# A change to a kernel

A Trainium2 kernel in raw Bass. Each change is traced through the code before it is run; then its result is given, and at the end why.

## The inputs

The reference program's inputs, by name, type and shape:

~~~text
L0_attn_x: float32 [4, 1024, 128]
L0_attn_Wqkv: float32 [128, 384]
L0_attn_Wo: float32 [128, 128]
L0_attn_conv_w: float32 [128, 7]
L0_ffn_gate_W: float32 [128, 8]
L0_ffn_W1: float32 [8, 128, 64]
L0_ffn_b1: float32 [8, 64]
L0_ffn_W2: float32 [8, 64, 128]
L0_ffn_b2: float32 [8, 128]
L0_ffn_Ws1: float32 [128, 64]
L0_ffn_bs1: float32 [64]
L0_ffn_Ws2: float32 [64, 128]
L0_ffn_bs2: float32 [128]
L0_ffn_route_scale: float32 []
~~~

## The kernel

This version passes the check below. Parts that the changes do not touch are left out, as marked.

~~~python
from contextlib import ExitStack
import numpy as np
import concourse.bass as bass
from concourse import mybir
F32 = mybir.dt.float32
BF16 = mybir.dt.bfloat16
ALU = mybir.AluOpType
ACT = mybir.ActivationFunctionType
AX_X = mybir.AxisListType.X
P = 128
HEADS = 8
HD = P // HEADS
TAPS = 7
EXPERTS = 8
HID = 64
T = 1024
NT = T // P
HALF = 512
TPH = HALF // P
EPS = 1e-5
BIG = 3.0e38
PRE = 512
VPRE = 64
LOW = -1
TERMS = [128, 512, 256, 0, 1, 2, 4, 8, 16, 32, 64, LOW]
NM = len(TERMS)
M_LOW = TERMS.index(LOW)
M_128 = TERMS.index(128)
M_TILES = TERMS.index(512)
M_SHIFT = TERMS.index(1)
SHIFTS = TERMS[M_SHIFT:M_LOW]
NV = M_LOW
# ... lines 33 to 38 stand in the diff
N_PSA_FULL, N_PSA_FREE = 16, 14
PSA_V_TOK, PSA_FK_TOK, PSA_SCORES, PSA_SCORES_T, PSA_X, PSA_K, PSA_Q, PSA_V = range(8)
PSA_AHEAD = 2 * 4
N_PRODUCTS = (4, 6, 8)
N_SOFTMAX_STEPS = 5
N_CONV_STEPS = 2 * TAPS - 1
N_FRONT = 3
N_HIDDEN = 4
X3, C4, LOGITS = range(N_FRONT)
N_GATE_STEPS = 24
def upto(b, per_batch, n):
    return b * per_batch + n
def filled(b, use, half):
    return upto(b, N_PSA_FULL, PSA_AHEAD + 2 * use + half + 1)
def psF_bank(u, use):
    return upto(u, N_FRONT + N_HIDDEN, use) % 2
def freed(b, use, half):
    return upto(b, N_PSA_FREE, PSA_AHEAD + 2 * (use - (use > PSA_SCORES_T)) + half + 1)
class Chain:
    def __init__(self, sem, per_batch):
        self.sem, self.per_batch = sem, per_batch
    def start(self, eng, b):
        self.eng, self.b, self.n = eng, b, 0
    def __call__(self, ins):
        self.n += 1
        ins.then_inc(self.sem, 1)
        self.eng.wait_ge(self.sem, upto(self.b, self.per_batch, self.n))
    def done(self):
        assert self.n == self.per_batch, (self.n, self.per_batch)
def block_kernel(nc, x, Wqkv, Wo, conv_w, gate_W, W1, b1, W2, b2, Ws1, bs1, Ws2, bs2, route_scale, out):
    B = x.shape[0]
    x_tok = x.rearrange("b (j p) c -> b p j c", p=P)
    out_tok = out.rearrange("b (j p) c -> b p j c", p=P)
    with ExitStack() as ctx:
# ... lines 73 to 76 left out
        def sem(name):
            return ctx.enter_context(nc.semaphore(name))
        ctx.enter_context(nc.allow_non_contiguous_dma(reason="small bias vectors"))
        ident = sb("ident", [P, P])
# ... lines 81 to 95 left out
        bs1c = sb("bs1c", [P, 1])
# ... lines 97 to 147 left out
        gT = sb("gT", [24, HALF], BF16)
        hid = sb("hid", [P, CH, T])
        y_out = sb("y_out", [P, NT, P])
        psA = psum("psA", [P, 2, HALF])
        psG = psum("psG", [P, 2, HALF])
        psH = psum("psH", [P, HALF])
        psY = psum("psY", [P, HALF])
        psF = psum("psF", [P, 2, HALF])
        wqkv_ld, conv_ld, wo_ld, ffn_ld = sem("wqkv_ld"), sem("conv_ld"), sem("wo_ld"), sem("ffn_ld")
        x_in_ld, x_res_ld, out_stored = sem("x_in_ld"), sem("x_res_ld"), [sem(f"out_stored{h}") for h in range(2)]
        pool_set, zeros_set, consts_ready = sem("pool_set"), sem("zeros_set"), sem("consts_ready")
        ident_ready = sem("ident_ready")
        w_zeroed, w_means, w_centred = sem("w_zeroed"), sem("w_means"), sem("w_centred")
        stats1 = sem("stats1")
        bn_done = sem("bn_done")
        ln1_ready, ln2_ready, ln3_ready, ln4_ready = sem("ln1_ready"), sem("ln2_ready"), sem("ln3_ready"), sem("ln4_ready")
        ln1_step, ln2_step, ln3_step, ln4_step = sem("ln1_step"), sem("ln2_step"), sem("ln3_step"), sem("ln4_step")
        xn_ready, xn_kept = sem("xn_ready"), sem("xn_kept")
        psA_full, psA_free, scores_read = sem("psA_full"), sem("psA_free"), sem("scores_read")
        k_feat, q_feat = sem("k_feat"), sem("q_feat")
        fk_ready, fq_ready = sem("fk_ready"), sem("fq_ready")
        kv_summed, kv_ready = sem("kv_summed"), sem("kv_ready")
        prod_ready, group_summed = sem("prod_ready"), sem("group_summed")
        logit_ready, prob_ready, softmax_step = sem("logit_ready"), sem("prob_ready"), sem("softmax_step")
        v_shifted, low_ready, low_used = sem("v_shifted"), sem("low_ready"), sem("low_used")
        pool_prod_ready = sem("pool_prod_ready")
        terms_ready, terms_summed = sem("terms_ready"), sem("terms_summed")
        conv_step, hT_ready, y_ready, yc_ready = sem("conv_step"), sem("hT_ready"), sem("y_ready"), sem("yc_ready")
        ss2_ready, x2_ready, ss3_ready, xn3_ready = sem("ss2_ready"), sem("x2_ready"), sem("ss3_ready"), sem("xn3_ready")
        front_full, front_free = sem("front_full"), sem("front_free")
        hidden_full, hidden_free = sem("hidden_full"), sem("hidden_free")
        gates_turned = sem("gates_turned")
        gate_spread, gated = sem("gate_spread"), sem("gated")
        gate_step, gT_ready, experts_summed = sem("gate_step"), sem("gT_ready"), sem("experts_summed")
        ss4_ready, out_ready = sem("ss4_ready"), sem("out_ready")
        softmax_chain = Chain(softmax_step, N_SOFTMAX_STEPS)
        conv_chain = Chain(conv_step, N_CONV_STEPS)
        def bank(tile):
            return tile // TPH, bass.ts(tile % TPH, P)
        def product(eng, s, q):
            off = TERMS[SLOTS * q + s]
            t0 = HALF if off == 512 else 0
            return eng.tensor_tensor(prods[:, QUADS * (s % 2) + q, t0:T], qT[:, t0:T],
                                     kT[:, PRE - off + t0:PRE - off + T], ALU.mult)
        def x2_of(u):
            return x2[:] if u < 2 * B - 2 else qexp[:].rearrange("p (j c) -> p j c", c=P)
        def front(u, use):
            if u < 2 * B - 2:
# ... lines 196 to 202 stand in the diff
            return psA[:, u % 2, :]
        block = ctx.enter_context(nc.Block())
        @block.sync
        def _(sp):
            sp.dma_start(x_in[:], x_tok[0]).then_inc(x_in_ld, 16)
            sp.dma_start(wqkv[:], Wqkv).then_inc(wqkv_ld, 16)
            sp.dma_start(cw[:], conv_w).then_inc(conv_ld, 16)
            sp.dma_start(wo[:], Wo).then_inc(wo_ld, 16)
            sp.dma_start(x_res[:], x_tok[0]).then_inc(x_res_ld, 16)
            sp.wait_ge(w_zeroed, 2)
            sp.dma_start(w1[:, 0:EXPERTS * HID].rearrange("d (e h) -> d e h", e=EXPERTS),
                         W1.rearrange("e d h -> d e h")).then_inc(ffn_ld, 16)
            sp.dma_start(w1[:, 4 * P:4 * P + EXPERTS], gate_W).then_inc(ffn_ld, 16)
            sp.dma_start(w1[:, 4 * P + HID:5 * P], Ws1).then_inc(ffn_ld, 16)
            sp.dma_start(w2[:, 0:4, :], W2.rearrange("(c e) h n -> (e h) c n", e=2)).then_inc(ffn_ld, 16)
            for part in range(3):
                sp.dma_start(w2[8 * part:8 * part + 8, 4, :], b2).then_inc(ffn_ld, 16)
            sp.dma_start(w2[24:25, 4, :], bs2.rearrange("(a n) -> a n", a=1)).then_inc(ffn_ld, 16)
            sp.dma_start(w2[HID:P, 4, :], Ws2).then_inc(ffn_ld, 16)
            sp.dma_start(b1c[:], b1.rearrange("(c e) h -> (e h) c", e=2)).then_inc(ffn_ld, 16)
            sp.dma_start(bs1c[HID:P, :], bs1.rearrange("(h a) -> h a", a=1)).then_inc(ffn_ld, 16)
            sp.dma_start(rscale[:], route_scale.rearrange("(a n) -> a n", a=1).to_broadcast([P, 1])).then_inc(ffn_ld, 16)
            def load_next(b):
                sp.wait_ge(xn_ready, upto(b, NT, NT))
                sp.dma_start(x_in[:], x_tok[b + 1]).then_inc(x_in_ld, 16)
            def load_residual(b):
                sp.wait_ge(x2_ready, upto(b, NT, 0))
                sp.dma_start(x_res[:], x_tok[b]).then_inc(x_res_ld, 16)
            def shift_v(b):
                sp.wait_ge(psA_free, freed(b, PSA_V_TOK, 1))
                for n, off in enumerate(SHIFTS):
                    sp.dma_start(v_shift[off:P, n], v_tok[0:P - off]).then_inc(v_shifted, 16)
                    sp.dma_start(v_shift[0:off, n, 1:NT], v_tok[P - off:P, 0:NT - 1]).then_inc(v_shifted, 16)
            def store(u):
                sp.wait_ge(out_ready, upto(u, TPH, TPH))
                tiles = slice(u % 2 * TPH, (u % 2 + 1) * TPH)
                sp.dma_start(out_tok[u // 2][:, tiles], y_out[:, tiles]).then_inc(out_stored[u % 2], 16)
            for b in range(B + 1):
                if b < B - 1:
                    load_next(b)
                if b < B:
# ... lines 244 to 246 left out
                if 1 <= b < B:
# ... lines 248 to 250 left out
            store(2 * B - 1)
            for half in range(2):
                sp.wait_ge(out_stored[half], upto(B, N_DMA, 0))
        N_FFN_LD = 16 * 12
        @block.gpsimd
        def _(pool):
            nc.gpsimd.memset(neg_half[:], -0.5)
            nc.gpsimd.memset(ident[:], 0.0)
# ... lines 259 to 264 left out
            nc.gpsimd.affine_select(out=ident[:], in_=ident[:], compare_op=ALU.not_equal, fill=1.0, base=0,
# ... lines 266 to 282 left out
            def more_constants():
                for m, off in enumerate(TERMS):
# ... lines 285 to 290 left out
                for n, off in enumerate(SHIFTS):
# ... lines 292 to 294 left out
                for part in range(3):
                    v = gate_sel[:].rearrange("r c (a n) -> r c a n", a=2)
                    nc.gpsimd.affine_select(out=v, in_=v, compare_op=ALU.not_equal, fill=1.0, base=-EXPERTS * part,
                                            pattern=[[-2, 4], [-1, 2], [0, HID]],
# ... lines 299 to 332 left out
            def conv_taps(b, shifts):
                for shift in shifts:
                    conv_chain(nc.gpsimd.tensor_scalar(tapT[:], vT[:, VPRE - shift:VPRE - shift + T],
                                                       cw[:, TAPS - 1 - shift:TAPS - shift], 0.0,
                                                       ALU.mult, ALU.add))
                    conv_chain(nc.gpsimd.tensor_tensor(convT[:], convT[:], tapT[:], ALU.add))
            def ln2(u):
                pool.wait_ge(ss2_ready, u + 1)
                cols = slice(u % 2 * TPH, (u % 2 + 1) * TPH)
                rstd_of(var2, ss2[:, cols], 1.0 / P, rstd2, ln2_step, u + 1, cols).then_inc(ln2_ready, 1)
            def ln3(u):
                pool.wait_ge(ss3_ready, u + 1)
                cols = slice(u % 2 * TPH, (u % 2 + 1) * TPH)
                rstd_of(var3, ss3[:, cols], 1.0 / P, rstd3, ln3_step, upto(u, 2, 1), cols).then_inc(ln3_step, 1)
                pool.wait_ge(ln3_step, upto(u, 2, 2))
                nc.gpsimd.tensor_tensor(nmr3[:, cols], neg_mean[:, u // 2 % 3, cols], rstd3[:, cols],
                                        ALU.mult).then_inc(ln3_ready, 1)
            def ln4(u):
                pool.wait_ge(ss4_ready, u + 1)
                cols = slice(u % 2 * TPH, (u % 2 + 1) * TPH)
                rstd_of(var4, ss4[:, cols], 1.0 / P, rstd4, ln4_step, u + 1, cols).then_inc(ln4_ready, 1)
            ln1(0)
            constants()
            more_constants()
            products(0, (1,))
            for b in range(B + 1):
                attn, ffn, more = b < B, b >= 1, b < B - 1
# ... lines 360 to 369 stand in the diff
                    ln3(u1)
                if attn:
                    conv_start(b)
                    conv_taps(b, range(1, TAPS))
                    conv_chain.done()
                if ffn and attn:
                    ln4(u0)
                if attn:
                    ln2(2 * b)
                if more:
                    products(b + 1, (1,))
                if attn:
                    ln3(2 * b)
                if not attn:
                    ln3(u1)
                    ln4(u0 - 1)
                    ln4(u0)
                    ln4(u1)
        @block.scalar
        def _(act):
            def copy(dst, src):
                return nc.scalar.activation(dst, src, ACT.Copy)
# ... lines 392 to 402 stand in the diff
                act.wait_ge(yc_ready, upto(b, 2, 0))
                copy(xn_res[:], xn[:]).then_inc(xn_kept, 1)
            def evacuate_x(b):
                for half in range(2):
                    evacuate(b - 1, PSA_X, half, xnT[:, bass.ts(half, HALF)])
            def evacuate_k(b):
                for half in range(2):
                    evacuate(b - 1, PSA_K, half, kT[:, PRE + half * HALF:PRE + (half + 1) * HALF])
            def evacuate_q(b):
                for half in range(2):
                    evacuate(b - 1, PSA_Q, half, qT[:, bass.ts(half, HALF)])
            def evacuate_v(b):
                act.wait_ge(conv_step, upto(b, N_CONV_STEPS, 0))
                for half in range(2):
                    evacuate(b - 1, PSA_V, half, vT[:, VPRE + half * HALF:VPRE + (half + 1) * HALF])
            def features(b):
                act.wait_ge(psA_free, freed(b - 1, PSA_Q, 1))
                nc.scalar.activation(kexp[:], kT[:, PRE:PRE + T], ACT.Exp)
                nc.scalar.activation(fkT[:], kT[:, PRE:PRE + T], ACT.Relu).then_inc(k_feat, 1)
                nc.scalar.activation(qexp[:], qT[:], ACT.Exp)
                act.wait_ge(low_used, b)
                nc.scalar.activation(fqT[:], qT[:], ACT.Relu).then_inc(q_feat, 1)
            def token_major_v(b):
                act.wait_ge(terms_ready, upto(b, NT, 0))
                for half in range(2):
                    evacuate(b, PSA_V_TOK, half, v_tok[:, half * TPH:(half + 1) * TPH, :].rearrange("p j c -> p (j c)"))
            def token_major_fk(b):
                for half in range(2):
                    evacuate(b, PSA_FK_TOK, half, fk_tok[:, half * TPH:(half + 1) * TPH, :].rearrange("p j c -> p (j c)"))
            def scores(b):
                for half in range(2):
                    evacuate(b, PSA_SCORES, half, scoresT[:, bass.ts(half, HALF)])
# ... lines 435 to 437 left out
            def unit_tiles(u):
                return range(u % 2 * TPH, (u % 2 + 1) * TPH)
            def half_cols(u):
                return bass.ts(u % 2, HALF)
            def norm2(u):
                act.wait_ge(yc_ready, u + 1)
                for j in unit_tiles(u):
                    last = nc.scalar.activation(squares[:, j, :], yc[:, j, :], ACT.Square, accum_out=ss2[:, j:j + 1])
                last.then_inc(ss2_ready, 1)
            def norm3_squares(u):
                for n, j in enumerate(unit_tiles(u)):
                    act.wait_ge(x2_ready, upto(u, TPH, n + 1))
                    last = nc.scalar.activation(squares[:, j, :], x2_of(u)[:, j, :], ACT.Square,
                                                bias=neg_mean[:, u // 2 % 3, j:j + 1], accum_out=ss3[:, j:j + 1])
                last.then_inc(ss3_ready, 1)
            def normalise3(u):
                act.wait_ge(ln3_ready, u + 1)
                for j in unit_tiles(u):
                    last = nc.scalar.activation(xn3[:, j, :], x2_of(u)[:, j, :], ACT.Identity, bias=nmr3[:, j:j + 1],
                                                scale=rstd3[:, j:j + 1])
                last.then_inc(xn3_ready, 1)
            def evacuate_x3(u):
                act.wait_ge(front_full, upto(u, N_FRONT, 1))
                copy(x3T[:, half_cols(u)], front(u, X3)).then_inc(front_free, 1)
            def gate_logits(u):
                act.wait_ge(front_full, upto(u, N_FRONT, 2))
                copy(gate_shared[:, half_cols(u)], front(u, C4)).then_inc(front_free, 1)
                act.wait_ge(front_full, upto(u, N_FRONT, 3))
                if u:
                    act.wait_ge(gate_step, upto(u - 1, N_GATE_STEPS, 1))
                nc.scalar.activation(gexp[:], front(u, LOGITS)[:, 0:TPH * EXPERTS].rearrange("p (j e) -> p j e", e=EXPERTS),
                                     ACT.Exp, scale=-1.0).then_inc(front_free, 1)
            def hidden(u, chunks):
                if u == 0:
                    act.wait_ge(ffn_ld, N_FFN_LD)
                for c in chunks:
                    act.wait_ge(hidden_full, upto(u, N_HIDDEN, c + 1))
                    nc.scalar.activation(hid[:, c, half_cols(u)], hidden_bank(u, c), ACT.Gelu,
                                         bias=b1c[:, c:c + 1]).then_inc(hidden_free, 1)
            def shared_hidden(u):
                nc.scalar.activation(hid[HID:P, 4, half_cols(u)], gate_shared[HID:P, half_cols(u)], ACT.Gelu,
                                     bias=bs1c[HID:P, :])
            def gates_expert_major(u):
                act.wait_ge(gates_turned, u + 1)
                parts = psG[0:24, 1, :].bitcast(BF16)[:, 0:HALF]
                copy(gT[:], parts).then_inc(gT_ready, 1)
                copy(hid[0:24, 4, half_cols(u)], parts).then_inc(gT_ready, 1)
            def norm4(u):
                act.wait_ge(experts_summed, u + 1)
                y = outputs(u)
                for n, j in enumerate(unit_tiles(u)):
                    last = nc.scalar.activation(squares4[:, j, :], y[:, bass.ts(n, P)], ACT.Square, accum_out=ss4[:, j:j + 1])
                last.then_inc(ss4_ready, 1)
            normalise1(0)
            evacuate_x(0)
            evacuate_k(0)
            evacuate_q(0)
            features(0)
            evacuate_v(0)
            for b in range(B + 1):
                attn, ffn, more = b < B, b >= 1, b < B - 1
                u0, u1 = 2 * b - 2, 2 * b - 1
                if attn:
                    if b == 0:
                        token_major_v(b)
                    if b == 0:
                        token_major_fk(b)
                    if ffn:
                        evacuate_x3(u0)
                    if ffn:
                        gate_logits(u0)
                    keep_normed(b)
# ... lines 510 to 544 stand in the diff
                        norm2(2 * b + 1)
                        normalise3(2 * b)
                    if more:
                        evacuate_v(b + 1)
                    if more and b:
                        features(b + 1)
                    if more:
                        token_major_v(b + 1)
                        token_major_fk(b + 1)
                        norm3_squares(2 * b)
                        norm2(2 * b + 1)
                        normalise3(2 * b)
                        if ffn:
                            norm4(u1)
                else:
                    evacuate_x3(u0)
                    norm3_squares(u1)
                    gate_logits(u0)
                    normalise3(u1)
# ... lines 564 to 574 stand in the diff
                    norm4(u1)
        @block.vector
        def _(dve):
            nc.vector.memset(w1[:, 4 * P:5 * P], 0.0).then_inc(w_zeroed, 1)
            nc.vector.memset(w2[:, 4, :], 0.0).then_inc(w_zeroed, 1)
            nc.vector.memset(hid[0:32, 4, :], 1.0)
            nc.vector.memset(hid[32:HID, 4, :], 0.0)
            nc.vector.memset(ksum_sel[:], 0.0).then_inc(zeros_set, 1)
            def stats(b):
                dve.wait_ge(x_in_ld, upto(b, N_DMA, 16))
                for j in range(NT):
                    last = nc.vector.bn_stats(bn[:, j, :], x_in[:, j, :])
                last.then_inc(bn_done, 1)
                dve.wait_ge(bn_done, upto(b, 1, 1))
                for j in range(NT):
                    last = nc.vector.bn_aggr(mv[:, j, :], bn[:, j, :])
                last.then_inc(stats1, 1)
            def centre_weights():
                dve.wait_ge(consts_ready, 1)
                nc.vector.tensor_copy(identb[:], ident[:])
                dve.wait_ge(wo_ld, 16)
                nc.vector.tensor_reduce(row_mean[:, 0:1], wo[:], AX_X, ALU.add)
                dve.wait_ge(ffn_ld, N_FFN_LD)
                nc.vector.tensor_reduce(row_mean[:, 1:1 + CH], w2[:], AX_X, ALU.add).then_inc(w_means, 1)
                dve.wait_ge(w_means, 1)
                nc.vector.tensor_scalar(row_mean[:], row_mean[:], 1.0 / P, None, ALU.mult).then_inc(w_means, 1)
                dve.wait_ge(w_means, 2)
                nc.vector.tensor_scalar(wo[:], wo[:], row_mean[:, 0:1], None, ALU.subtract)
                nc.vector.tensor_tensor(w2[:], w2[:], row_mean[:, 1:1 + CH].unsqueeze(2).to_broadcast([P, CH, P]),
                                        ALU.subtract).then_inc(w_centred, 1)
# ... lines 605 to 612 left out
            def products(b, s, beside=lambda n: None):
# ... lines 614 to 618 left out
                for n, q in enumerate(mine):
# ... lines 620 to 653 left out
            def weigh_low(b):
                dve.wait_ge(low_ready, upto(b, 1, 1))
                for half, src in enumerate((psH, psY)):
                    tiles = slice(half * TPH, (half + 1) * TPH)
                    w = wgt[:, tiles, M_LOW, :].unsqueeze(3).to_broadcast([P, TPH, HEADS, HD])
                    ins = nc.vector.tensor_tensor(low_terms[:, tiles].rearrange("p j (h d) -> p j h d", d=HD),
# ... lines 660 to 682 left out
            def add_conv(b, half):
                dve.wait_ge(terms_summed, upto(b, NT, TPH * (half + 1)))
                dve.wait_ge(conv_step, upto(b, N_CONV_STEPS, N_CONV_STEPS))
                cols = bass.ts(half, HALF)
                nc.vector.tensor_tensor(hT[:, cols], psH[:], convT[:, cols], ALU.add).then_inc(hT_ready, 1)
            def add_normed(b, half):
                dve.wait_ge(y_ready, upto(b, 2, half + 1))
                dve.wait_ge(xn_kept, upto(b, 1, 1))
                tiles = slice(half * TPH, (half + 1) * TPH)
                nc.vector.tensor_tensor(yc[:, tiles, :], psY[:].rearrange("p (j c) -> p j c", c=P),
                                        xn_res[:, tiles, :], ALU.add).then_inc(yc_ready, 1)
            def residual(u, beside=lambda n: None):
# ... lines 695 to 697 left out
                if 0 < b < B - 1:
# ... lines 699 to 703 left out
            def gates(u, steps):
# ... lines 705 to 707 left out
                tt, ts, red = nc.vector.tensor_tensor, nc.vector.tensor_scalar, nc.vector.tensor_reduce
# ... lines 709 to 711 left out
                for n in steps:
                    if n == 0:
                        dve.wait_ge(front_free, upto(u, N_FRONT, 3))
                    if n or u:
                        dve.wait_ge(gate_step, upto(u, N_GATE_STEPS, n))
                    if n == 0:
                        ins = ts(den_, gexp[:], 1.0, None, ALU.add)
                    elif n == 1:
                        ins = rec(sig, den_)
                    elif n == 2:
                        ins = ts(score, sig, rscale[:], None, ALU.mult)
# ... lines 723 to 755 left out
                    elif n == 19:
                        if u:
                            dve.wait_ge(gates_turned, u)
# ... lines 759 to 768 left out
            def gate_hidden(u, chunks):
                cols = bass.ts(u % 2, HALF)
                for c in chunks:
                    dve.wait_ge(gate_spread, upto(u, 4, c + 1))
                    nc.vector.tensor_tensor(hid[:, c, cols], hid[:, c, cols], psG[:, c % 2, :],
                                            ALU.mult).then_inc(gated, 1)
            def finish(u):
# ... lines 776 to 778 left out
                for n in range(TPH):
                    j = u % 2 * TPH + n
                    y = outputs(u)[:, bass.ts(n, P)]
# ... lines 782 to 786 left out
            for b in range(B + 1):
                attn, ffn, more = b < B, b >= 1, b < B - 1
                u0, u1 = 2 * b - 2, 2 * b - 1
                if attn:
# ... lines 791 to 794 left out
                    if more:
# ... lines 796 to 799 left out
                    products(b, 1)
                def gate_step_of(u, first):
                    def beside(n):
                        if attn and ffn:
                            gates(u, (first + n,))
                    return beside
                if attn and b >= 2:
                    finish(u0 - 1)
                if ffn:
                    residual(u1, gate_step_of(u0, 0))
                if attn:
                    products(b, 2, gate_step_of(u0, 4))
                    linear_state(b, gate_step_of(u0, 6))
                    if b == 0:
                        dve.wait_ge(consts_ready, 2)
                    if ffn:
                        gates(u0, range(8, 24))
                    softmax_logits(b)
                    if ffn:
                        gate_hidden(u0, range(0, 4))
                    softmax_weights(b)
                    weigh_low(b)
                    for j in range(NT):
                        def two_gate_steps(n):
                            if ffn and j < TPH:
                                gates(u1, range(2 * (3 * j + n), 2 * (3 * j + n + 1)))
                        weigh(b, j, two_gate_steps)
                        if ffn:
                            if j == 3:
                                finish(u0)
                            if j in (5, 6):
                                gate_hidden(u1, range(2 * (j - 5), 2 * (j - 4)))
                        if j == TPH:
                            add_conv(b, 0)
                        if j == TPH + 1:
                            add_normed(b, 0)
                    residual(2 * b)
                    add_conv(b, 1)
                    if more:
                        key_features(b + 1)
                    add_normed(b, 1)
                else:
                    gates(u0, range(0, 24))
                    gates(u1, range(0, 24))
                    gate_hidden(u0, range(0, 4))
                    finish(u0 - 1)
                    gate_hidden(u1, range(0, 4))
                    finish(u0)
                    finish(u1)
        @block.tensor
        def _(pe):
            def claim_psA(b, use, half):
                if use == PSA_X:
                    if b >= 0:
                        pe.wait_ge(scores_read, upto(b, 2, half + 1))
                elif use == PSA_V_TOK:
                    pe.wait_ge(psA_free, freed(b - 1, PSA_V, half))
                else:
                    pe.wait_ge(psA_free, freed(b, use - 1, half))
            def turn(b, use, src, later_half=None):
                for j in range(NT):
                    h, cols = bank(j)
# ... lines 862 to 865 left out
                    ins = pe.transpose(psA[:, h, cols], src(j), ident[:])
                    if j % TPH == TPH - 1:
                        ins.then_inc(psA_full, 1)
            def project(b, use, part):
                for half in range(2):
                    claim_psA(b, use, half)
                    pe.matmul(psA[:, half, :], wqkv[:, bass.ts(part, P)], xnT[:, bass.ts(half, HALF)],
                              start=True, stop=True).then_inc(psA_full, 1)
            def turn_x(b):
                pe.wait_ge(xn_ready, upto(b, NT, TPH if b == 0 else NT))
                turn(b - 1, PSA_X, lambda j: xn[:, j, :], later_half=(xn_ready, NT) if b == 0 else None)
            def project_k(b):
                project(b - 1, PSA_K, 1)
# ... lines 879 to 884 left out
            def token_major_fk(b):
                pe.wait_ge(fk_ready, upto(b, 1, 1))
                turn(b, PSA_FK_TOK, lambda j: fkT[:, bass.ts(j, P)])
# ... lines 888 to 894 left out
            def sum_heads(b, s):
# ... lines 896 to 901 left out
                for half in range(2):
                    if s == 0:
                        claim_psA(b, PSA_SCORES, half)
                    cols = bass.ts(half, HALF)
# ... lines 906 to 918 left out
            def turn_scores(b):
                turn(b, PSA_SCORES_T, lambda j: scoresT[:, bass.ts(j, P)])
            def low(b):
# ... lines 922 to 924 left out
                for j in range(NT):
                    dst = (psY if j // TPH else psH)[:, bass.ts(j % TPH, P)]
                    ins = pe.matmul(dst, fqT[:, bass.ts(j, P)], kv[:], start=True, stop=True)
                ins.then_inc(low_ready, 1)
            def sum_terms(b, j):
# ... lines 930 to 934 left out
                dst = psH[:, bass.ts(j % TPH, P)]
                pe.matmul(dst, low_terms[:, j, :], ident[:], is_transpose=True, start=True, stop=False)
                live = [m for m in range(NV) if TERMS[m] < P or TERMS[m] // P <= j]
                for m in live:
                    ins = pe.matmul(dst, terms[:, j % TERM_BUFS, m, :], ident[:], is_transpose=True,
                                    start=False, stop=(m == live[-1]))
                ins.then_inc(terms_summed, 1)
            def output(b, half):
# ... lines 943 to 947 left out
                for j in range(TPH * half, TPH * (half + 1)):
                    ins = pe.matmul(psY[:, bass.ts(j % TPH, P)], hT[:, bass.ts(j, P)], wo[:], start=True, stop=True)
                ins.then_inc(y_ready, 1)
            def unit_tiles(u):
                return range(u % 2 * TPH, (u % 2 + 1) * TPH)
            def half_cols(u):
                return bass.ts(u % 2, HALF)
            def turn_x3(u):
                if u == 2 * B - 2:
                    pe.wait_ge(hT_ready, 2 * B)
                elif u == 2 * B - 1:
                    pe.wait_ge(front_free, upto(u, N_FRONT, 0))
# ... lines 960 to 962 left out
                for n, j in enumerate(unit_tiles(u)):
                    ins = pe.transpose(front(u, X3)[:, bass.ts(n, P)], xn3[:, j, :], ident[:])
                ins.then_inc(front_full, 1)
            def gate_logits(u):
                if u == 2 * B - 2:
                    pe.wait_ge(yc_ready, 2 * B)
                elif u < 2 * B - 2 and u:
                    pe.wait_ge(hidden_free, upto(u, N_HIDDEN, 0))
                pe.wait_ge(front_free, upto(u, N_FRONT, 1))
                pe.matmul(front(u, C4), w1[:, 4 * P:5 * P], x3T[:, half_cols(u)], start=True, stop=True).then_inc(front_full, 1)
            def turn_logits(u):
                pe.wait_ge(front_free, upto(u, N_FRONT, 2))
                for n, j in enumerate(unit_tiles(u)):
                    ins = pe.transpose(front(u, LOGITS)[:, bass.ts(n, EXPERTS)], gate_shared[0:EXPERTS, bass.ts(j, P)],
                                       ident[0:EXPERTS, 0:EXPERTS])
                ins.then_inc(front_full, 1)
            def hidden(u, chunks):
                for c in chunks:
                    if c >= 2 or u >= 2 * B - 2:
                        pe.wait_ge(hidden_free, upto(u, N_HIDDEN, c - 1))
                    else:
                        pe.wait_ge(front_free, upto(u, N_FRONT, c + 2))
                    pe.matmul(hidden_bank(u, c), w1[:, bass.ts(c, P)], x3T[:, half_cols(u)],
                              start=True, stop=True).then_inc(hidden_full, 1)
            def gates_expert_major(u):
                if u:
                    pe.wait_ge(gated, upto(u, 4, 0))
                pe.wait_ge(gate_step, upto(u, N_GATE_STEPS, N_GATE_STEPS))
                dst = psG[0:24, 1, :].bitcast(BF16)
                for n in range(TPH):
                    ins = pe.transpose(dst[:, bass.ts(n, P)], gparts[:, n].rearrange("p a e -> p (a e)"), identb[:])
                ins.then_inc(gates_turned, 1)
            def spread_gates(u, chunks):
                for c in chunks:
                    if c == 0 and u % 2 == 0 and 0 < u < 2 * B - 2:
                        pe.wait_ge(out_ready, upto(u, TPH, 0))
                    if c < 2:
                        pe.wait_ge(gT_ready, upto(u, 2, c + 1))
# ... lines 1001 to 1007 stand in the diff
                        pe.wait_ge(out_ready, upto(u - 1, TPH, 0))
                elif u % 2 == 0:
                    pe.wait_ge(low_used, u // 2 + 2)
                dst = outputs(u)
# ... lines 1012 to 1023 stand in the diff
            project_q(0)
            project_v(0)
            for b in range(B + 1):
                attn, ffn, more = b < B, b >= 1, b < B - 1
                u0, u1 = 2 * b - 2, 2 * b - 1
                if attn:
                    if b == 0:
                        token_major_v(b)
                        token_major_fk(b)
                        pe.wait_ge(consts_ready, 1)
                    sum_heads(b, 0)
                    if ffn:
                        turn_x3(u0)
                        gate_logits(u0)
                    linear_state(b, b == 0)
                    if ffn:
                        turn_logits(u0)
                    sum_heads(b, 1)
                    if ffn:
                        hidden(u0, range(0, 2))
                    sum_heads(b, 2)
                    if ffn:
# ... lines 1046 to 1063 stand in the diff
                    for j in range(NT):
                        if ffn:
                            if j == 2:
                                hidden(u1, range(2, 4))
                            if j == 4:
                                gates_expert_major(u1)
                            if j in (5, 6):
# ... lines 1071 to 1082 stand in the diff
                            output(b, 0)
                    output(b, 1)
                    if more:
                        token_major_v(b + 1)
                        token_major_fk(b + 1)
                    if ffn:
                        experts_out(u1)
                else:
                    turn_x3(u0)
                    gate_logits(u0)
                    turn_logits(u0)
                    hidden(u0, range(0, 2))
                    turn_x3(u1)
                    gate_logits(u1)
# ... lines 1097 to 1109 stand in the diff
def kernel(**inputs):
    import concourse.bacc as bacc
    from concourse.bass_utils import run_bass_kernel_spmd
    nc = bacc.Bacc("TRN2", target_bir_lowering=False, num_devices=1)
    arrays, args = {}, []
    for name in _INS:
        a = np.ascontiguousarray(inputs[name])
        if a.ndim == 0:
            a = a.reshape(1)
        arrays[name] = a
        args.append(nc.dram_tensor(name, a.shape, mybir.dt.from_np(a.dtype), kind="ExternalInput").ap())
    shape = inputs['L0_attn_x'].shape
    args.append(nc.dram_tensor("out", shape, F32, kind="ExternalOutput").ap())
    block_kernel(nc, *args)
    r = run_bass_kernel_spmd(nc, [arrays], core_ids=[0])
    return r.results[0]["out"]
~~~

## The check

Each version is built for the chip and then run in the instruction-level simulator with its race detector on. The run must end, and the outputs must be finite and agree with the reference within bounds. A version can fail by a data race, a semaphore race, a deadlock, NaN or inf, wrong values, a read of memory that it has not written, or a refusal by the build. The simulator fills memory that was never written with NaN and refuses most reads of bytes that still belong to an earlier tile. The race detector takes semaphore waits and drains, with what follows from them, as order. Queue order serves between TensorE's matmuls and transposes, except in the row-tile case below; on another engine it does not order a compute instruction's write after an earlier compute instruction's read, whatever the distance. It also counts as data races, when nothing orders them, two engines on one PSUM bank and 32-partition quadrant, reads included; two matmuls from different row tiles of one tiling mode into one bank and quadrant; and two Pool instructions in which different Q7 cores both read or both write the same 16 partitions, the cores being counted from each operand's start partition. A wait on an engine's compute instruction covers its earlier compute instructions. Most reads of SBUF or PSUM bytes last written under another tensor's name are refused, padding included.

## Change 1, to the kernel above

~~~diff
--- before.py
+++ after.py
@@ -33,6 +33,7 @@
 SLOTS, QUADS = 3, 4
 POOL_PRODUCTS = ((1, 0), (1, 1), (2, 0))
 TERM_BUFS = 4
+WARM_UP = 28
 CH = 5
 N_DMA = 16
 N_SHIFT_DMA = 16 * 2 * len(SHIFTS)
@@ -196,7 +197,7 @@
                 return psF[:, psF_bank(u, use), :]
             return psY[:] if use == C4 else psH[:]
         def hidden_bank(u, c):
-            return psF[:, psF_bank(u, N_FRONT + c), :]
+            return psF[:, psF_bank(u, N_FRONT + c) if u < 2 * B - 2 else c % 2, :]
         def outputs(u):
             if u < 2 * B - 3:
                 return psG[:, 0, :] if u % 2 else psY[:]
@@ -360,10 +361,10 @@
                 u0, u1 = 2 * b - 2, 2 * b - 1
                 if ffn:
                     ln2(u1)
+                if 2 <= b < B:
+                    ln4(u0 - 1)
                 if attn:
                     products(b, (2,))
-                if 2 <= b < B:
-                    ln4(u0 - 1)
                 if more:
                     ln1(b + 1)
                 if ffn and attn:
@@ -392,11 +393,11 @@
             def evacuate(b, use, half, dst):
                 act.wait_ge(psA_full, filled(b, use, half))
                 copy(dst, psA[:, half, :]).then_inc(psA_free, 1)
-            def normalise1(b):
+            def normalise1(b, tiles=range(NT)):
                 act.wait_ge(ln1_ready, upto(b, 1, 1))
                 if b:
                     act.wait_ge(xn_kept, upto(b - 1, 1, 1))
-                for j in range(NT):
+                for j in tiles:
                     nc.scalar.activation(xn[:, j, :], x_in[:, j, :], ACT.Identity, bias=nmr1[:, j:j + 1],
                                          scale=rstd1[:, j:j + 1]).then_inc(xn_ready, 1)
             def keep_normed(b):
@@ -510,35 +511,34 @@
                     if ffn:
                         norm3_squares(u1)
                         hidden(u0, range(0, 2))
+                    if more and b:
+                        normalise1(b + 1, range(0, TPH))
                     scores(b)
+                    if more:
+                        normalise1(b + 1, range(TPH if b else 0, NT))
                     if ffn:
                         normalise3(u1)
                         hidden(u0, range(2, 4))
                         shared_hidden(u0)
                         gates_expert_major(u0)
                         evacuate_x3(u1)
-                    if b == 0:
-                        normalise1(b + 1)
                     exponentials(b)
                     if ffn:
                         gate_logits(u1)
-                    if more and b:
-                        normalise1(b + 1)
-                    if ffn:
-                        hidden(u1, range(0, 2))
-                        norm4(u0)
                     if more:
                         evacuate_x(b + 1)
-                    if ffn:
+                        evacuate_k(b + 1)
+                    if ffn:
+                        hidden(u1, range(0, 2))
+                    if more:
+                        evacuate_q(b + 1)
+                    if ffn:
+                        norm4(u0)
                         hidden(u1, range(2, 4))
                         shared_hidden(u1)
-                    if more:
-                        evacuate_k(b + 1)
-                        evacuate_q(b + 1)
+                        gates_expert_major(u1)
                     if b == 0:
                         features(b + 1)
-                    if ffn:
-                        gates_expert_major(u1)
                     norm2(2 * b)
                     if not more:
                         norm3_squares(2 * b)
@@ -564,11 +564,12 @@
                     evacuate_x3(u1)
                     gate_logits(u1)
                     hidden(u0, range(0, 2))
+                    gates_expert_major(u0)
                     norm4(u0 - 1)
                     hidden(u0, range(2, 4))
+                    hidden(u1, range(0, 2))
                     shared_hidden(u0)
-                    gates_expert_major(u0)
-                    hidden(u1, range(4))
+                    hidden(u1, range(2, 4))
                     shared_hidden(u1)
                     gates_expert_major(u1)
                     norm4(u0)
@@ -1001,7 +1002,7 @@
                     else:
                         pe.wait_ge(gated, upto(u, 4, c - 1))
                     pe.matmul(psG[:, c % 2, :], gate_sel[:, c, :], gT[:], start=True, stop=True).then_inc(gate_spread, 1)
-            def experts_out(u):
+            def experts_out(u, tiles=range(TPH)):
                 if u >= 2 * B - 3:
                     pe.wait_ge(scores_read, 2 * B)
                     if u == 2 * B - 1:
@@ -1012,12 +1013,16 @@
                 pe.wait_ge(hidden_free, upto(u, N_HIDDEN, 4))
                 pe.wait_ge(gT_ready, upto(u, 2, 2))
                 pe.wait_ge(gated, upto(u, 4, 4))
-                for n, j in enumerate(unit_tiles(u)):
+                for n in tiles:
+                    j = u % 2 * TPH + n
                     for c in range(CH):
                         ins = pe.matmul(dst[:, bass.ts(n, P)], hid[:, c, bass.ts(j, P)], w2[:, c, :],
                                         start=(c == 0), stop=(c == CH - 1))
-                ins.then_inc(experts_summed, 1)
+                if n == TPH - 1:
+                    ins.then_inc(experts_summed, 1)
             pe.wait_ge(ident_ready, 1)
+            for n in range(WARM_UP):
+                pe.transpose(psG[:, 0, bass.ts(n % TPH, P)], ident[:], ident[:])
             pe.wait_ge(wqkv_ld, 16)
             turn_x(0)
             project_k(0)
@@ -1046,18 +1051,23 @@
                         hidden(u0, range(2, 4))
                     turn_scores(b)
                     low(b)
+                    if b == 0:
+                        pe.wait_ge(w_centred, 1)
                     if ffn:
                         turn_x3(u1)
                         gates_expert_major(u0)
-                        spread_gates(u0, range(2))
+                    if more:
+                        turn_x(b + 1)
+                    if ffn:
+                        spread_gates(u0, range(0, 2))
                         gate_logits(u1)
                         spread_gates(u0, range(2, 4))
                         turn_logits(u1)
+                    if more:
+                        project_k(b + 1)
+                    if ffn:
                         hidden(u1, range(0, 2))
                     if b == 0:
-                        pe.wait_ge(w_centred, 1)
-                        turn_x(b + 1)
-                        project_k(b + 1)
                         project_q(b + 1)
                     if ffn:
                         experts_out(u0)
@@ -1071,12 +1081,8 @@
                                 spread_gates(u1, range(2 * (j - 5), 2 * (j - 4)))
                         if more:
                             if j == 1 and b:
-                                turn_x(b + 1)
-                            if j == 3 and b:
-                                project_k(b + 1)
-                            if j == 4 and b:
                                 project_q(b + 1)
-                            if j == 6:
+                            if j == 5:
                                 project_v(b + 1)
                         sum_terms(b, j)
                         if j == TPH:
@@ -1097,13 +1103,14 @@
                     turn_logits(u1)
                     gates_expert_major(u0)
                     hidden(u0, range(2, 4))
-                    spread_gates(u0, range(0, 2))
                     hidden(u1, range(0, 2))
-                    spread_gates(u0, range(2, 4))
+                    spread_gates(u0, range(0, 4))
                     hidden(u1, range(2, 4))
                     gates_expert_major(u1)
-                    spread_gates(u1, range(0, 4))
-                    experts_out(u0)
+                    experts_out(u0, range(0, 2))
+                    spread_gates(u1, range(0, 2))
+                    experts_out(u0, range(2, 4))
+                    spread_gates(u1, range(2, 4))
                     experts_out(u1)
 _INS = ['L0_attn_x', 'L0_attn_Wqkv', 'L0_attn_Wo', 'L0_attn_conv_w', 'L0_ffn_gate_W', 'L0_ffn_W1', 'L0_ffn_b1',
         'L0_ffn_W2', 'L0_ffn_b2', 'L0_ffn_Ws1', 'L0_ffn_bs1', 'L0_ffn_Ws2', 'L0_ffn_bs2', 'L0_ffn_route_scale']
~~~

### Trace

1. The diff, hunk by hunk.
 - `WARM_UP = 28`, a constant.
 - `hidden_bank`: psF bank is `c % 2` for u >= 2B-2.
 - Pool: `ln4(u0 - 1)` ahead of `products(b, (2,))`.
 - ACT `normalise1` takes tiles and touches xn and xn_ready.
 - ACT loop: normalise1 is split around `scores(b)`; evacuate_x/k/q, norm4(u0), hidden(u1) and gates_expert_major(u1) are reordered (psA, kT, qT, psF, gT, hid).
 - ACT tail: `gates_expert_major(u0)` precedes hidden(u0, 2..3); hidden(u1, 0..1) precedes `shared_hidden(u0)`.
 - PE `experts_out` takes tiles, with one increment at n == 3; 28 warm-up transposes go into psG bank 0.
 - PE loop: turn_x, project_k, project_q and project_v move earlier; the w_centred wait moves.
 - PE tail: spreads and the halves of experts_out are interleaved.

2. Warm-up. `pe.wait_ge(ident_ready, 1)` stands before the transposes of `ident[:]`. n runs 0..27, columns `n % 4`, so only the 512 fp32 of psG bank 0 are written. Later psG bank 0 writers are on PE too, and DVE reads only after a `gate_spread` increment by a later PE matmul. This closes.

3. `hidden_bank`. For u = 2B-3, `psF_bank(u, 3 + c)` is (7u + 3 + c) % 2, and 7u is odd, so the bank is c % 2. For u = 2B-2, c = 0 takes bank 0 and waits `hidden_free` >= 4u-1, which is chunk 2 of unit 2B-3, the last user of bank 0. c = 1 waits 4u, chunk 3, bank 1. For u = 2B-1, c = 0 waits on chunk 2 of u0 and c = 1 on chunk 3. The banks match the waits.

4. Could the main loop block? PE turn_x(b+1) waits for xn_ready of all tiles and for scores_read. ACT issues normalise1 before and after `scores(b)`, while turn_scores(b) is already ahead on PE. ACT then needs gates_turned(u0) and front_full X3(u1), both issued by PE before turn_x(b+1). After exponentials(b), ACT gate_logits(u1) needs PE's C4 and LOGITS, which sit behind spread(u0) and gated(u0), supplied by DVE. The bodies of exponentials and softmax_logits are left out. ACT evacuate_k precedes hidden(u1, 0..1), as project_k precedes them on PE. Evacuate_q precedes norm4(u0) and hidden(u1, 2..3); PE has project_q at j = 1 and those chunks at j = 2. No cycle shows.

5. Does evacuate_k(b+1) overwrite kT too early? Its `psA_full` comes from a project_k issued after turn_scores(b), which needs the scores of sum_heads(b, 2), formed from the products of kT. The product reads are therefore finished. evacuate_q is later still.

6. `experts_out` split. For range(0, 2), n ends at 1 and nothing is incremented; for range(2, 4), n ends at 3 and there is one increment. The default call ends at n = 3. The experts_summed count stays one per unit.

7. ACT tail, u0 = 2B-2, in order: hidden(u0, 0..1), gates_expert_major(u0), norm4(u0-1), hidden(u0, 2..3), hidden(u1, 0..1), shared_hidden(u0), hidden(u1, 2..3), shared_hidden(u1), gates_expert_major(u1). Does gate_hidden(u0, 2) on DVE multiply `hid[:, 2]` before ACT wrote it? gT_ready no longer covers it. PE, however, issues hidden(u1, 0..1) ahead of spread(u0, 0..3), and chunk 1 waits `hidden_free` >= 4*u1, meaning all four chunks of u0. The gate_spread increments come after that wait, so DVE is ordered.

8. Who orders `shared_hidden(u0)` with its reader? It writes `hid[HID:P, 4, half_cols(u)]` and carries no `then_inc`. Before the change, the following gates_expert_major(u0) increments of gT_ready covered it, since a wait on an engine's compute instruction covers its earlier compute instructions. Now both gT_ready increments for u0 (reaching 2*u0 + 2) precede it. The first ACT increment after it is hidden(u1, 2), raising hidden_free to 4*u1 + 3.

9. The reader is `experts_out(u0, range(0, 2))`: at c = 4 the stationary operand is `hid[:, 4, bass.ts(j, P)]`, all 128 partitions, j = 0 and 1. Its waits are scores_read 2B; hidden_free >= 4*u0 + 4 (equal to 4*u1, before shared_hidden(u0)); gT_ready >= 2*u0 + 2 (before it); and gated >= 4*u0 + 4 (DVE). The out_ready wait applies only to u == 2B-1.

10. Does an earlier PE wait cover it? PE hidden(u1, 3) waits `hidden_free` >= 4*u1 + 2, which is ACT hidden(u1, 1), the instruction directly in front of shared_hidden(u0): one short. PE gates_expert_major(u1) waits gated >= 4*u1 and gate_step >= 24*(u1 + 1), both from DVE.

11. Could DVE carry the order through a left-out wait in `gates`? DVE runs gates(u0), gates(u1), gate_hidden(u0), then finish(u0-1). The printed gate_hidden waits only on gate_spread. Coverage would need DVE to wait on an ACT increment later than shared_hidden(u0), at least hidden_free 4*u1 + 3. That needs PE hidden(u1, 2), queued behind spread(u0, 2..3), which need gated from gate_hidden(u0), itself behind gates(u1). Such a wait would hang, so the unseen lines cannot close the gap in a version that runs. Pool's ln4 results reach DVE only in finish, after gate_hidden(u0).

12. Is the write perhaps ordered by queue order? The writer is ACT and the reader PE. The Trainium skill, in its architecture overview, says engines run in parallel and synchronise only through semaphores. The reading matmul can start while the Gelu on partitions 64..127 is still pending and take the values of unit 2B-4, or a mixture. `range(2, 4)` has added conditions: PE's spread(u1, 0..1) waits on gT_ready of u1, and those ACT copies come after shared_hidden(u0). So the second half is ordered, and only tiles 0 and 1 are exposed.

13. For u1, gates_expert_major(u1) still follows shared_hidden(u1), so gT_ready covers it. In the main loop both units keep that order too.

14. Weighing: counts, banks and queue orders hold elsewhere. The one fault is the unordered SBUF pair of ACT's write and PE's read of `hid[64:128, 4, 0:256]` in the last pass. It exists in the wait structure on every schedule, even where timing gives right numbers. A detector that follows semaphore order should report a data race; no deadlock or build refusal appears ahead of it.

Verdict before the run: it fails with a data race (chance of passing: 4 in 100).

### Result

The version failed with a data race.

~~~text
RaceCondition: Single-core race (core 0)
READ(hid) without proper synchronization with prior op WRITE(hid) which is Activation instruction #307, but this READ is only synchronized with Activation instructions through #306.
Prior Instruction I-1046 : ACT Activation out=[dt.float32@hid_set+331776:[[5120, 64], [1, 512]]] in=[dt.float32@gate_shared_set+65536:[[1024, 64], [1, 512]], dt.float32@bs1c_set+64:[[1, 64], [1, 1]], 1, 0] func=ActivationFunctionType.Gelu 
Current Instruction I-3356 :  PE Matmult out=[dt.float32@psA_set:[[1024, 128], [1, 128]]] in=[dt.float32@w2_set+512:[[640, 128], [1, 128]], dt.float32@hid_set+4096:[[5120, 128], [1, 128]]] start_tensor_calc=False stop_tensor_calc=True tile_size=(128, 128) tile_position=(0, 0) 
~~~

## Trying a fix

Steps 8 to 10 found it: Activation #307 is `shared_hidden(u0)`, and #306, the last one covered, is `hidden(u1, 1)`. The psA matmul reads `hid` chunk 4. Placed before `hidden(u0, range(2, 4))`, the write falls under the `hidden_free` wait in `experts_out` itself.

~~~diff
--- before.py
+++ after.py
@@ -567,7 +567,7 @@
                     gates_expert_major(u0)
                     norm4(u0 - 1)
+                    shared_hidden(u0)
                     hidden(u0, range(2, 4))
                     hidden(u1, range(0, 2))
-                    shared_hidden(u0)
                     hidden(u1, range(2, 4))
                     shared_hidden(u1)
~~~

The wait for `hidden_free` at 4*u0 + 4 now counts two ACT instructions issued after the Gelu of `shared_hidden(u0)`, so both halves of `experts_out(u0)` are ordered after it. No count changes and the Gelu adds no wait. Its input was copied by `gate_logits(u0)`, and the earlier reader of its columns finished before `norm4` of unit 2B-4. The remaining risk is a second race in the last pass that the first one hid. Chance of passing: 90 in 100.

The patched version passed the check.

The run passes, which bears out the cause and shows no second fault; the patched version was not run on a chip. The patch cures the fault with no new wait or count. It gives up a part of the change: `hidden(u1, range(0, 2))` again follows the shared Gelu, as now does `hidden(u0, range(2, 4))`. The place between those two calls would also serve, untested, through PE's last `hidden_free` wait in `hidden(u1, range(2, 4))`.

## Why change 1 failed

The check's rule decides: a wait on an engine's compute instruction covers that engine's earlier compute instructions, and none that come later. The Gelu had no `then_inc`. Before the change, `gates_expert_major(u0)` followed it on ACT, so `pe.wait_ge(gT_ready, upto(u, 2, 2))` covered it; the gT_ready waits of `spread_gates(u1, range(0, 4))`, then ahead of `experts_out(u0)`, covered it too.

A chip is exposed too: the Trainium skill's architecture overview says engines run in parallel and calls unsynchronised access to the same memory a real hazard. Whether stale values are actually read depends on timing; not run.

The trace in hindsight. Steps 8 to 10 decided it and hold: no `then_inc`, both gT_ready increments ahead of the Gelu, and PE's last cover "one short" of it.

Step 2 is incomplete: `outputs(u)` also gives psG bank 0 for odd u below 2B-3, which ACT reads in `norm4` after `experts_summed`; this comes later and harms nothing. Steps 4 and 11 touched left-out bodies. The failing run settles step 11's doubt, since no unseen wait extended the cover to the Gelu. It stopped at a race in the last pass, behind step 4's main loop, and so could not prove the absence of a deadlock in the rest of that pass; the patched version, whose main loop is the same, ran to the end. Step 12's exposure of tile 0 is confirmed; that of tile 1 follows from the same waits, but no message names it.

To carry over. When an instruction without its own increment is covered by a later one on its engine, moving that later instruction ahead of it requires a fresh look at every reader's waits. Moving a reader earlier in its queue likewise drops the cover of the waits it passes.
